# A change to a kernel

A Trainium2 kernel in raw Bass. Each change is traced through the code before it is run; then its result is given, and at the end why.

## The kernel

This version passes the check below. Parts that the changes do not touch are left out, as marked.

~~~python
from contextlib import ExitStack
import concourse.bass as bass
from concourse import mybir
ALU = mybir.AluOpType
ACT = mybir.ActivationFunctionType
F32 = mybir.dt.float32
F16 = mybir.dt.float16
I32 = mybir.dt.int32
AX_X = mybir.AxisListType.X
P = 128
B = 4
S = 256
T = 2
C = 512
CD = 96
KT = C // P
# ... lines 17 to 19 left out
FF = 4
# ... lines 21 to 26 left out
SEL0 = 64
SEL1 = 96
VW = DH1 + 1
# ... lines 30 to 36 stand in the diff
        "ident": 3.46, "down0": 0.76, "q1_ln": 5.19, "q1_xn": 5.34, "q1_xT": 1.66, "q1": 9.34, "k1": 2.61,
        "bounce": 9.52, "sT": 0.08, "oT": (4.08, 0.82), "aT": (3.6, 0.93), "y0": (3.23, 1.35), "v0": (4.7, 1.22),
        "k0": (-3.25, 0.76), "q0_ln": -6.62, "q0_xn": -1.88, "q0_xT": -0.3, "q0": (0.99, 0.95), "v1": 0.3,
        "zeros": -0.77, "wipe": -3.06, "init": (1.9, 2.63), "stack": 2.57, "rows": 3.42},
    1: {"max": (1.92, 0.8), "av": (1.04, 0.72), "f_ln": 1.67, "f_xn": 10.53, "f_xT": -6.55, "up0": (1.44, 0.53),
# ... lines 42 to 49 left out
SHIFTED = {
# ... lines 51 to 116 left out
    (7, 'place'): 12.22, (7, 'q1'): 12.16, (7, 'q1_ln'): 10.64, (7, 'q1_xT'): 16.15, (7, 'q1_xn'): 1.87,
    (7, 'rank'): 10.22, (7, 'round'): 2.49, (7, 'route'): 19.43, (7, 'rows'): 0.8, (7, 'sT'): 3.64,
    (7, 'send'): 24.75, (7, 'shares'): 16.74, (7, 'slope'): 9.45, (7, 'split'): (-0.51, 1.6), (7, 'stack'): 4.54,
    (7, 'stage'): (1.81, 1.72), (7, 'up0'): (-2.99, 0.88), (7, 'v1'): 0.87, (7, 'y0'): (-2.38, 1.92),
# ... lines 121 to 130 stand in the diff
        heads = H0 if it < B else H1
        if place >= heads:
            it, place = it + 1, place - heads
        placed.append((it, place, len(placed), step))
    first = [("init", 0), ("warm", 10), ("ln", "q0", 0), ("split_w", 0), ("cT", 0), ("warm", 6), ("xn", "q0", 0), ("k0", 0, 0), ("warm", 4), ("xT", "q0", 0), ("k0", 0, 1), ("k0", 0, 2), ("k0", 0, 3),
# ... lines 136 to 146 left out
    for it in range(2 * B):
        layer, b = it // B, it % B
        heads = H0 if layer == 0 else H1
        at = PLACES[layer]
        def step(name, *what, n=0):
            place = SHIFTED.get((it, name), at[name])
# ... lines 153 to 221 left out
        if it == 2 * B - 2:
# ... lines 223 to 225 left out
            for name in ("route", "shares", "compare", "rank", "best", "count", "place", "weights", "send", "fetch"):
                step(name, name, 0)
            for q in range(GROUPS):
                step("gT", "gT", 0, q, n=q)
    order = [what for _, _, _, what in sorted(placed)]
# ... lines 231 to 239 stand in the diff
                ("xT", "q1", b), ("q1", b), ("y1", b), ("ln", "ex", b), ("xn", "ex", b), ("xT", "ex", b), ("logits", b)]
        at = [order.index(what) for what in turn]
        assert at == sorted(at), turn
    return order
# ... lines 244 to 254 left out
def build(nc, t, out):
    ctx = ExitStack()
    with ctx:
        def sb(name, shape, dt=F32):
            return ctx.enter_context(nc.sbuf_tensor(name, shape, dt))
        def sem(name):
            return ctx.enter_context(nc.semaphore(name))
        def sems(name, n):
            return [sem(f"{name}{i}") for i in range(n)]
        ident = sb("ident", [P, P])
        x_sb = sb("x_sb", [P, B * T, P])
        cT = sb("cT", [CD, 2, B * C], F16)
# ... lines 267 to 295 left out
        v0 = sb("v0", [P, 2, KT, H0 * DH0])
        VR = VW * H1 + 32 - VW
        v1 = v0[:, 0, :, :].rearrange("p k n -> p (k n)")[:, 0:2 * KT * VR].rearrange("p (b k n) -> p b k n", b=2, k=KT)
        stage = v0[:, 1, 0:2, :]
        probs = sb("probs", [P, 8, KT * S])
# ... lines 301 to 303 left out
        xT = sb("xT", [P, 2, S])
        late = kS[:, 0, :, :].rearrange("p h n -> p (h n)").bitcast(F32)
        room = kx[:, :, :, :].rearrange("p s m n -> p (s m n)").bitcast(F32)
        at = [0]
        def part(n, dt=F32):
            n = -(-n * (2 if dt is F16 else 4) // 4)
            at[0] += n
            v = room[:, at[0] - n:at[0]]
            return v if dt is F32 else v.bitcast(dt)
# ... lines 313 to 335 left out
        taken, takenT0 = late[:, 0:SLOTS * WIDE], late[:, SLOTS * WIDE:SLOTS * (WIDE + P)].bitcast(F16)
        taken = taken.rearrange("p (t n) -> p t n", n=WIDE)
        before = part(P, F16)
        all_ones = part(P, F16)
        expert_id = part(2 * SLOTS).bitcast(I32).rearrange("p (i t) -> p i t", i=2)
# ... lines 341 to 346 stand in the diff
            return xe[:, i, :] if i < NT else rows1[:, i - NT, 0:P]
        gs = sb("gs", [P, 4, NT])
        tri = sb("tri", [P, E, E])
# ... lines 350 to 353 left out
        psums = sb("psums", [P, 4, S])
        mrow = sb("mrow", [4, S], F16)
        sg = probs[:, 0, :].rearrange("p (a b) -> p a b", a=2)
        hp = probs[:, 1, :].rearrange("p (a b) -> p a b", a=2)
# ... lines 358 to 363 stand in the diff
                  for v in (takenT0, probs[:, 5:7, :].rearrange("p i n -> p (i n)")[:, 0:SLOTS * P].bitcast(F16))]
        p_sc = ctx.enter_context(nc.psum_tensor("p_sc", [P, 2, 512], F32))
        p_o = ctx.enter_context(nc.psum_tensor("p_o", [P, 2, 512], F32))
        p_misc = ctx.enter_context(nc.psum_tensor("p_misc", [P, 4, 512], F32))
        d_in = [nc.dram_tensor(f"slots_in{i}", (SLOTS * P, (P, WIDE)[i]), F32).ap() for i in range(2)]
        d_out = nc.dram_tensor("slots_out", (SLOTS * P, P), F32).ap()
        d_rows = nc.dram_tensor("token_rows", (3 + 2 * NT * P + SLOTS * P, P), F32).ap()
# ... lines 371 to 373 left out
        ld_wk0, ld_w0, ld_wc, ld_w1, ld_w2 = (sem(f"ld_{n}") for n in ("wk0", "w0", "wc", "w1", "w2"))
        wc_hi, wc_split, c_hi = sem("wc_hi"), sem("wc_split"), sem("c_hi")
        ld_stage = sems("ld_stage", 2)
        stage_free = sem("stage_free")
        stack_copied = sem("stack_copied")
        warm_set = sem("warm_set")
        const_pe, zero_kb, stack_init = sem("const_pe"), sem("zero_kb"), sem("stack_init")
        misc_full = sems("misc_full", 4)
        misc_free = sems("misc_free", 4)
        ln_var, ln_rstd, ln_xn = sem("ln_var"), sem("ln_rstd"), sem("ln_xn")
        k_hi, q_hi = sem("k_hi"), sem("q_hi")
        kA_landed, qA_landed = sems("kA_landed", 2), sems("qA_landed", 2)
        kB_landed, qB_landed = sem("kB_landed"), sem("qB_landed")
        kS_landed, qS_landed = sems("kS_landed", 2), sems("qS_landed", 2)
        k_bounced, q_bounced = sem("k_bounced"), sem("q_bounced")
        rows_set = sem("rows_set")
        sc_full, sc_free = sems("sc_full", 2), sems("sc_free", 2)
        sums_set = sem("sums_set")
        av_done, o_free = sem("av_done"), sem("o_free")
        f0b1_set, breaks, nodes, hidden = sem("f0b1_set"), sem("breaks"), sem("nodes"), sem("hidden")
        gate_dif, gate_exp, ex_kept = sem("gate_dif"), sem("gate_exp"), sem("ex_kept")
        mask_set, slots_set, experts_set = sem("mask_set"), sem("slots_set"), sem("experts_set")
        zeroed, sent, taken_hi = sem("zeroed"), sem("sent"), sem("taken_hi")
        ld_taken = sems("ld_taken", GROUPS)
        gu_full, sg_done, hp_done, hT_full, hh_done, hl_done = (sem(n) for n in ("gu_full", "sg_done", "hp_done", "hT_full", "hh_done", "hl_done"))
# ... lines 399 to 404 stand in the diff
        dve_chain, pool_chain = sem("dve_chain"), sem("pool_chain")
        stored = sem("stored")
# ... lines 407 to 415 stand in the diff
                pe.wait_ge(misc_free[bank], use - 1)
            misc[key] = (bank, use)
            return p_misc[:, bank, :], misc_full[bank]
        def misc_wait(eng, key):
            bank, use = misc[key]
            eng.wait_ge(misc_full[bank], use)
            return p_misc[:, bank, :], misc_free[bank]
        def misc_done(eng, key):
            bank, use = misc[key]
            eng.wait_ge(misc_free[bank], use)
# ... lines 426 to 433 left out
        def _(pe):
            def transposes(key, parts):
                ps, full = misc_take(pe, key)
                at = 0
# ... lines 438 to 441 left out
                last.then_inc(full, 1)
            def context(b):
# ... lines 444 to 448 left out
            def warm(n):
# ... lines 450 to 452 left out
            def keys0(b, m):
# ... lines 454 to 457 left out
                ps, full = misc_take(pe, ("k0", b, m))
                for i, (ws, cs) in enumerate(((0, 0), (1, 0), (0, 1))):
                    last = pe.matmul(ps, wc[:, ws, m * P:(m + 1) * P], cT[:, cs, b * C:(b + 1) * C], start=(i == 0), stop=(i == 2))
                last.then_inc(full, 1)
            def values0(b, kt):
                if b == 0 and kt == 0:
                    pe.wait_ge(wc_split, 2)
                ps, full = misc_take(pe, ("v0", b, kt))
# ... lines 466 to 468 left out
                last.then_inc(full, 1)
            def xt(kind, b):
# ... lines 471 to 473 left out
            def queries0(b, i):
# ... lines 475 to 478 left out
                ps, full = misc_take(pe, ("q0", b, i))
# ... lines 480 to 482 left out
                last.then_inc(full, 1)
            def maxima(layer, b, h):
# ... lines 485 to 495 left out
                for i in range(T):
                    ps, full = misc_take(pe, ("max", layer, b, h, i))
                    pe.matmul(ps, q[:, i * P:(i + 1) * P], k, start=True, stop=True).then_inc(full, 1)
            def rows(layer, b, g):
# ... lines 500 to 503 left out
            def scores(layer, b, h):
# ... lines 505 to 564 left out
            def project0(b, i):
# ... lines 566 to 568 left out
                ps, full = misc_take(pe, ("y0", b, i))
# ... lines 570 to 572 left out
            def up0(b, i):
                n = norms.index(("f", b))
                misc_done(pe, ("xT", "f", b))
                ps, full = misc_take(pe, ("h0", b, i))
# ... lines 577 to 579 left out
                last.then_inc(full, 1)
            def down0(b):
                pe.wait_ge(hidden, b + 1)
                ps, full = misc_take(pe, ("z0", b))
# ... lines 584 to 588 left out
                last.then_inc(full, 1)
            def keys1(b):
                if b == 0:
                    pe.wait_ge(ld_w2, 16 * 9)
                ps, full = misc_take(pe, ("k1", b))
                at = 2 * H0 * DH0
                for i, (ws, cs) in enumerate(((0, 0), (1, 0), (0, 1))):
                    last = pe.matmul(ps, wc[:, ws, at:at + P], cT[:, cs, b * C:(b + 1) * C], start=(i == 0), stop=(i == 2))
                last.then_inc(full, 1)
            def values1(b):
                ps, full = misc_take(pe, ("v1", b))
                at = 2 * H0 * DH0 + P
# ... lines 601 to 604 left out
                last.then_inc(full, 1)
            def queries1(b):
                n = norms.index(("q1", b))
                misc_done(pe, ("xT", "q1", b))
                ps, full = misc_take(pe, ("q1", b))
                pe.matmul(ps[:, 0:S], wq1[:, :], xT[:, n % 2, :], start=True, stop=True).then_inc(full, 1)
# ... lines 611 to 618 left out
            def up1(b):
                misc_done(pe, ("aT1", b))
                ps, full = misc_take(pe, ("h1", b))
                for f in range(2):
                    last = pe.matmul(ps[:, f * S:(f + 1) * S], f1w1[:, f * P:(f + 1) * P], aT[:, 0:S], start=True, stop=True)
                last.then_inc(full, 1)
            def down1(b):
                misc_done(pe, ("h1", b))
                ps, full = misc_take(pe, ("y1", b))
# ... lines 628 to 631 left out
                last.then_inc(full, 1)
            def logits(b):
                n = norms.index(("ex", b))
                misc_done(pe, ("xT", "ex", b))
                ps, full = misc_take(pe, ("logits", b))
                for i in range(T):
                    last = pe.matmul(ps[:, i * E:(i + 1) * E], xT[:, n % 2, i * P:(i + 1) * P], wg[:, :], start=True, stop=True)
                last.then_inc(full, 1)
            def count(half):
# ... lines 641 to 643 left out
                ps, full = misc_take(pe, ("count", half))
# ... lines 645 to 649 left out
                for i in range(NT):
                    last = pe.matmul(ps[:, NT * E:NT * E + E], all_ones[:, :], mask[:, i, :], start=(i == 0), stop=(i == NT - 1))
                last.then_inc(full, 1)
            def taken_t(half, q):
                pe.wait_ge(ld_taken[q], 16 * (half + 1))
                transposes(("gT", half, q), [taken[:, t, 0:P] for t in range(4 * q, min(4 * q + 4, SLOTS))])
# ... lines 656 to 662 stand in the diff
                    pe.wait_ge(experts_set, half + 1)
                misc_done(pe, ("gT", half, j // 4))
                chosen[k] = pe.value_load(expert_id[0:1, half, j:j + 1], min_val=0, max_val=E - 1)
                if k == 0:
                    pe.wait_ge(stage_free, 3 * E)
                    ring["short"] = True
                    for i in range(2):
                        pe.wait_ge(misc_free[i], ring[i])
# ... lines 671 to 673 left out
                at = slice(j * P, (j + 1) * P)
# ... lines 675 to 679 left out
            def hidden_t(k):
# ... lines 681 to 684 left out
                    pe.wait_ge(hl_done, k - 1)
                for f in range(FF):
                    last = pe.transpose(p_o[:, k % 2, f * P:(f + 1) * P], hp[:, k % 2, f * P:(f + 1) * P], ident[:, :])
# ... lines 688 to 693 stand in the diff
                    pe.matmul(ps[:, 0:2 * P], hh[:, k % 2, 0, f * P:(f + 1) * P], w, start=(f == 0), stop=False)
                for f in range(FF):
                    w = ew2[:, bass.ds(chosen[k], 1), f, 0, :].rearrange("p e n -> p (e n)")
# ... lines 697 to 703 stand in the diff
            for kind, *at in order:
                if kind in steps:
                    steps[kind](*at)
        @block.vector
        def _(dve):
            chain = [0]
            def link(ins):
                chain[0] += 1
                ins.then_inc(dve_chain, 1)
                dve.wait_ge(dve_chain, chain[0])
# ... lines 714 to 736 left out
            def split_w(n):
                cols = slice(0, H0 * DH0) if n == 0 else slice(H0 * DH0, None)
                dve.wait_ge(wc_hi, n + 1)
                dve.tensor_tensor(wc[:, 1, cols], wc_in[:, cols], wc[:, 0, cols], ALU.subtract).then_inc(wc_split, 1)
            def context(b):
                dve.wait_ge(c_hi, b + 1)
                ps, free = misc_wait(dve, ("cT", b))
                cols = slice(b * C, (b + 1) * C)
                dve.tensor_tensor(cT[:, 1, cols], ps[0:CD, :], cT[:, 0, cols], ALU.subtract).then_inc(free, 1)
            def keys0(b, m):
                dve.wait_ge(k_hi, b * M0 + m + 1)
                ps, free = misc_wait(dve, ("k0", b, m))
                dve.tensor_tensor(kx[:, 1, m, :], ps, kx[:, 0, m, :], ALU.subtract).then_inc(free, 1)
            def queries0(b, i):
                dve.wait_ge(q_hi, b * 2 + i + 1)
                ps, free = misc_wait(dve, ("q0", b, i))
                dve.tensor_tensor(qx[:, 1, 2 * i:2 * i + 2, :].rearrange("p m n -> p (m n)"), ps,
                                  qx[:, 0, 2 * i:2 * i + 2, :].rearrange("p m n -> p (m n)"), ALU.subtract).then_inc(free, 1)
            def maxima(layer, b, h):
# ... lines 756 to 758 left out
            def init(n):
# ... lines 760 to 763 left out
            def rows(layer, b, g):
# ... lines 765 to 773 left out
            def heads_t(b, i):
                ps, free = misc_wait(dve, ("oT", b, i))
                dve.tensor_tensor(a0[:, :].rearrange("p (h d) -> p h d", h=H0), ps.rearrange("p (h d) -> p h d", h=H0),
                                  rden[:, i, 0:H0].unsqueeze(2).broadcast_to([P, H0, DH0]), ALU.mult).then_inc(free, 1)
            def add_to_x(b, key, bias, tiles=slice(0, T)):
# ... lines 779 to 781 left out
                dve.tensor_tensor(biased, ps[:, 0:n * P].rearrange("p (a b) -> p a b", a=n),
                                  bias.unsqueeze(1).broadcast_to([P, n, P]), ALU.add).then_inc(free, 1)
# ... lines 784 to 838 left out
            def heads_t1(b, i):
# ... lines 840 to 842 left out
                dve.tensor_tensor(a0[:, i * P:(i + 1) * P].rearrange("p (h d) -> p h d", h=H1), cols[:, :, 0:DH1],
                                  rden[:, i, :].unsqueeze(2).broadcast_to([P, H1, DH1]), ALU.mult).then_inc(free, 1)
# ... lines 845 to 852 left out
            def route(half):
# ... lines 854 to 856 left out
                def wide(v):
                    return v.unsqueeze(2).broadcast_to([P, NT, E])
                link(dve.tensor_reduce(top, logit, AX_X, ALU.max))
                dve.tensor_tensor(dif, logit, wide(top), ALU.subtract).then_inc(gate_dif, 1)
            def shares(half):
# ... lines 862 to 867 left out
            def compare(half):
# ... lines 869 to 876 left out
            def rank(half):
# ... lines 878 to 883 left out
            def best(half):
# ... lines 885 to 891 left out
            def place(half):
                tiles, first, end, part = (tiles_of[:, i, :] for i in range(4))
# ... lines 894 to 897 left out
                ps, free = misc_wait(dve, ("count", half))
# ... lines 899 to 902 left out
                dve.scalar_tensor_tensor(pos, first.unsqueeze(1).broadcast_to([P, NT, E]), float(P),
                                         ps[:, 0:NT * E].rearrange("p (i e) -> p i e", i=NT), ALU.mult, ALU.add).then_inc(free, 1)
# ... lines 905 to 911 left out
                dve.tensor_scalar(slot_id[:, half, :, :], slot[:, 0:2, :], 1.0, None, ALU.subtract).then_inc(slots_set, 1)
# ... lines 913 to 917 left out
            def weights(half):
                slotted, this, other = (lg[:, i, :, :] for i in (7, 8, 1))
                link(dve.tensor_tensor(this, slotted, slot[:, 1, :].unsqueeze(2).broadcast_to([P, NT, E]), ALU.is_equal))
                link(dve.tensor_tensor(this, this, comb[:, :, :], ALU.mult))
# ... lines 922 to 927 stand in the diff
                at = slice(4 * q * P, min(4 * q + 4, SLOTS) * P)
                dve.tensor_tensor(takenT[half][:, 1, at], ps[:, 0:at.stop - at.start], takenT[half][:, 0, at], ALU.subtract).then_inc(free, 1)
            def numbers():
                dve.wait_ge(consts_set, 1)
# ... lines 932 to 937 stand in the diff
            def destinations():
                for q in range(GROUPS):
                    dve.wait_ge(ld_taken[q], 16 * 2)
                link(dve.tensor_tensor(is_first[:, :], taken[:, :, P + 1], slot_number[:, :], ALU.is_equal))
# ... lines 942 to 947 stand in the diff
                    dve.wait_ge(hT_full, k - 1)
                dve.tensor_tensor(hp[:, k % 2, :], sg[:, k % 2, :], p_sc[:, k % 2, :], ALU.mult).then_inc(hp_done, 1)
            def low(k):
                dve.wait_ge(hh_done, k + 1)
                dve.tensor_tensor(hh[:, k % 2, 1, :], p_o[:, k % 2, :], hh[:, k % 2, 0, :], ALU.subtract).then_inc(hl_done, 1)
            def result(k):
                dve.wait_ge(y_half, k + 1)
                if 4 <= k < SLOTS + 4:
                    dve.wait_ge(y_kept[k % 4], 16 * (k // 4))
                elif k >= 4:
                    dve.wait_ge(y_sent[k % 4], 16 * sent_of(k - 4))
                ps, free = misc_wait(dve, ("ym", k))
                dve.tensor_tensor(y_sb[:, k % 4, :], ps[:, 0:P], y_low[:, k % 2, :], ALU.add).then_inc(free, 1)
            def mix(half, i):
                if half == 0:
                    dve.wait_ge(picked[i], 16 * 2)
# ... lines 964 to 966 left out
                for s in range(2):
                    rows = picks[half][:, s if half == 0 else 1 - s, i, :]
                    last = dve.scalar_tensor_tensor(tokens, rows, share[:, half, s, i:i + 1], tokens, ALU.mult, ALU.add)
                    if s == 0:
                        link(last)
                last.then_inc(mixed, 1)
            dve.memset(warm_in.bitcast(F32), 0.0).then_inc(warm_set, 1)
# ... lines 974 to 980 stand in the diff
        @block.scalar
        def _(act):
# ... lines 983 to 985 left out
            def split_w(n):
# ... lines 987 to 995 left out
            def context(b):
                ps, _free = misc_wait(act, ("cT", b))
                act.copy(cT[:, 0, b * C:(b + 1) * C], ps[0:CD, :]).then_inc(c_hi, 1)
            def keys0(b, m):
                if b and m == 0:
                    stacked(act, b)
                ps, _free = misc_wait(act, ("k0", b, m))
                act.copy(kx[:, 0, m, :], ps).then_inc(k_hi, 1)
            def values0(b, kt):
                copy_out(v0[:, b % 2, kt, :], ("v0", b, kt))
            def xt(kind, b):
                n = norms.index((kind, b))
                copy_out(xT[:, n % 2, :], ("xT", kind, b), lambda ps: ps[:, 0:S])
            def queries0(b, i):
                if b and i == 0:
                    stacked(act, b)
                ps, _free = misc_wait(act, ("q0", b, i))
                act.copy(qx[:, 0, 2 * i:2 * i + 2, :].rearrange("p m n -> p (m n)"), ps).then_inc(q_hi, 1)
            def rows(layer, b, g):
# ... lines 1015 to 1018 left out
            def softmax(layer, b, h):
# ... lines 1020 to 1023 left out
                for half in range(2):
# ... lines 1025 to 1027 left out
                    act.activation(probs[:, h % 8, half * 512:(half + 1) * 512], p_sc[:, half, :], ACT.Exp,
                                   scale=(DH0 if layer == 0 else DH1) ** -0.5).then_inc(sc_free[half], 1)
            def outputs(layer, b, g, c):
# ... lines 1031 to 1049 left out
            def nodes_at(b):
                G, Y1 = (fixed[b // 2][:, i, :] for i in (2, 3))
                act.wait_ge(breaks, b + 1)
                act.activation(Y1, G, ACT.Gelu, bias=node_bias[:, 1:2], scale=1 / FIX).then_inc(nodes, 1)
                act.wait_ge(nodes, 2 * b + 1)
                act.activation(G, G, ACT.Gelu, bias=node_bias[:, 0:1], scale=1 / FIX).then_inc(nodes, 1)
            def keys1(b):
# ... lines 1057 to 1061 left out
                act.activation(kx[:, 0, 0, :], ps, ACT.Identity, bias=bk1[:, 0:1]).then_inc(k_hi, 1)
            def queries1(b):
# ... lines 1064 to 1068 left out
                act.activation(qx[:, 0, 0, :], ps[:, 0:S], ACT.Identity, bias=bq1[:, 0:1]).then_inc(q_hi, 1)
# ... lines 1070 to 1075 left out
            def shares(half):
                act.wait_ge(gate_dif, half + 1)
                act.activation(lg[:, 2, :, :], lg[:, 1, :, :], ACT.Exp).then_inc(gate_exp, 1)
            def taken_t(half, q):
                at = slice(4 * q * P, min(4 * q + 4, SLOTS) * P)
                ps, _free = misc_wait(act, ("gT", half, q))
                if half == 1 and q == 0:
                    act.wait_ge(av_done, 6 * B)
                act.copy(takenT[half][:, 0, at], ps[:, 0:at.stop - at.start]).then_inc(taken_hi, 1)
            def gated(k):
# ... lines 1086 to 1090 left out
                act.activation(sg[:, k % 2, :], p_misc[:, k % 2, :], ACT.Silu).then_inc(sg_done, 1)
            def high(k):
                act.wait_ge(hT_full, k + 1)
                if k >= 2:
                    misc_wait(act, ("ym", k - 2))
                act.copy(hh[:, k % 2, 0, :], p_o[:, k % 2, :]).then_inc(hh_done, 1)
            def result(k):
                ps, _free = misc_wait(act, ("ym", k))
# ... lines 1099 to 1105 stand in the diff
                if kind in steps:
                    steps[kind](*at)
        @block.gpsimd
        def _(pool):
            chain = [0]
            def link(ins):
                chain[0] += 1
                ins.then_inc(pool_chain, 1)
                pool.wait_ge(pool_chain, chain[0])
# ... lines 1115 to 1123 left out
            def init(n):
# ... lines 1125 to 1143 left out
            def sums(b, h):
# ... lines 1145 to 1150 left out
                tiles = [probs[:, h % 8, kt * S:(kt + 1) * S] for kt in range(KT)]
                link(pool.tensor_tensor(psums[:, h % 4, :], tiles[0], tiles[1], ALU.add))
                link(pool.tensor_tensor(psums[:, h % 4, :], psums[:, h % 4, :], tiles[2], ALU.add))
                pool.tensor_tensor(psums[:, h % 4, :], psums[:, h % 4, :], tiles[3], ALU.add).then_inc(sums_set, 1)
                pool.wait_ge(sums_set, u + 1)
# ... lines 1156 to 1162 stand in the diff
                        pool.wait_ge(sent, 16 * 2 * (half * NT + i))
# ... lines 1164 to 1179 stand in the diff
                    pool.wait_ge(dest_set, 1)
                pool.indirect_dma_start(d_rows, bass.IndirectOffsetOnAxis(ap=dest[:, k - SLOTS:k - SLOTS + 1], axis=0),
                                        y_sb[:, k % 4, :], None).then_inc(y_sent[k % 4], 16)
# ... lines 1183 to 1191 left out
            def split(c):
                w, e = (c % 2, c // 2) if c < 2 * E else (2, c - 2 * E)
                pool.wait_ge(ld_stage[c % 2], 16 * (c // 2 + 1))
                if w < 2:
                    high, low, whole = ew[w][:, e, 0, :], ew[w][:, e, 1, :], stage[:, c % 2, :]
                else:
                    high, low, whole = ew2[:, e, :, 0, :], ew2[:, e, :, 1, :], stage[:, c % 2, :].rearrange("p (f n) -> p f n", f=FF)
                link(pool.tensor_copy(high, whole))
                pool.tensor_tensor(low, whole, high, ALU.subtract).then_inc(stage_free, 1)
# ... lines 1201 to 1210 left out
            steps = {"ln": norm, "sum": sums, "init": init, "send": send, "consts": consts, "pick": pick, "dn": to_tokens, "split": split}
# ... lines 1212 to 1215 left out
        def _(sp):
# ... lines 1217 to 1222 left out
            sp.dma_start(x_sb[:, 0:T, :], x_in[:, 0, :, :]).then_inc(ld_x[0], 16)
            sp.dma_start(wq0[:, :], t["L0_xattn_Wq"]).then_inc(ld_w0, 16)
            sp.dma_start(wc_in[:, H0 * DH0:2 * H0 * DH0], t["L0_xattn_Wv"]).then_inc(ld_wc, 16)
            for i, name in enumerate(("L1_xattn_Wk", "L1_xattn_Wv")):
                at = 2 * H0 * DH0 + i * P
                sp.dma_start(wc_in[:, at:at + P], t[name]).then_inc(ld_wc, 16)
            sp.dma_start(raw[:, KT:, :], t["ctx_768"][1:B].rearrange("b (k p) d -> p (b k) d", p=P)).then_inc(ld_c[1], 16)
            sp.dma_start(x_sb[:, T:, :], t["x"][1:B].rearrange("b (i p) d -> p (b i) d", p=P)).then_inc(ld_x[1], 16)
            def stack0(b):
                def part(dst, src, i, low, landed):
                    sp.dma_start(dst[:, b % 2, i::2, :], src[64 * i:64 * i + 64, low, :, :]).then_inc(landed, 16)
# ... lines 1234 to 1248 left out
            def bounce(b):
# ... lines 1250 to 1254 left out
            def stack1(b):
# ... lines 1256 to 1259 left out
                for i in range(2):
                    heads = slice(8 * i, 8 * i + 8)
                    for scr, dst, landed in ((dk, kS, kS_landed), (dq, qS, qS_landed)):
# ... lines 1263 to 1269 stand in the diff
                misc_done(sp, ("z0", 1))
                sp.wait_ge(stack_init, 5)
                sp.dma_start(kS[3 * DH1:P, 1, :, :], kS[3 * DH1:P, 0, :, :]).then_inc(stack_copied, 16)
            experts = [t["L1_ffn_W1"], t["L1_ffn_W3"], t["L1_ffn_W2"].rearrange("e (f p) d -> e p f d", p=P)]
            def stage_in(c):
# ... lines 1275 to 1285 left out
            def fetch(half):
# ... lines 1287 to 1289 left out
                for q in range(GROUPS):
# ... lines 1291 to 1293 left out
                    sp.dma_start(taken[:, tiles, 0:(P, WIDE)[half]],
                                 d_in[half].rearrange("(t p) n -> p t n", p=P)[:, tiles, :]).then_inc(ld_taken[q], 16)
            def keep(k):
                if k >= SLOTS:
                    return
# ... lines 1299 to 1317 stand in the diff
                sp.dma_start(wo0[:, :, :], t["L0_xattn_Wo"].rearrange("(m p) n -> p m n", p=P)).then_inc(ld_w1, 16)
                sp.dma_start(f0w1[:, :], t["L0_ffn_w1"]).then_inc(ld_w1, 16)
                sp.dma_start(f0w2[:, :, :], t["L0_ffn_w2"].rearrange("(m p) n -> p m n", p=P)).then_inc(ld_w1, 16)
# ... lines 1321 to 1323 left out
                for dst, src in ((wq1, "L1_xattn_Wq"), (f1w1, "L1_xattn_W1"),
                                 (wg, "L1_ffn_Wg"), (f1b1, "L1_xattn_b1"), (bq1, "L1_xattn_bq"), (bk1, "L1_xattn_bk")):
                    sp.dma_start(dst[:, :], t[src]).then_inc(ld_w2, 16)
# ... lines 1327 to 1337 stand in the diff
def kernel(**inputs):
    import numpy as _np
    import concourse.bacc as _bacc
# ... lines 1341 to 1344 left out
    for name in _INS:
# ... lines 1346 to 1348 left out
        if name in ("L1_xattn_Wq", "L1_xattn_bq", "L1_xattn_Wk", "L1_xattn_bk"):
            axis = 0 if a.shape[1] == 1 else 1
# ... lines 1351 to 1358 left out
~~~

## The check

Each version is built for the chip and then run in the instruction-level simulator with its race detector on. The run must end, and the outputs must be finite and agree with the reference within bounds. A version can fail by a data race, a semaphore race, a deadlock, NaN or inf, wrong values, a read of memory that it has not written, or a refusal by the build. The simulator fills memory that was never written with NaN and refuses most reads of bytes that still belong to an earlier tile.

## Change 1, to the kernel above

~~~diff
--- before.py
+++ after.py
@@ -30,7 +30,9 @@
 NT = B * T // 2
 SLOTS = 2 * NT + E - 1
 GROUPS = -(-SLOTS // 4)
-WIDE = P + 2
+WIDE = P + 4
+LATE = 4
+DIRECT = 2 * SLOTS - LATE
 PLACES = {
     0: {"max": (1.86, 0.79), "sum": -0.41, "av": (3.3, 0.77), "f_ln": -2.84, "f_xn": -2.17, "f_xT": 4.05,
         "up0": (1.6, 0.1), "round": 7.85, "floor": 1.73, "nodes": -2.0, "slope": 6.04, "interp": 1.03,
@@ -121,10 +123,9 @@
     (7, 'y1'): 9.74}
 REST = [(0.12, 'oT1', 3, 0), (0.72, 'oT1', 3, 1), (1.17, 'aT1', 3), (1.4, 'h1', 3), (1.55, 'y1', 3),
         (1.93, 'ln', 'ex', 3), (2.05, 'xn', 'ex', 3), (3.06, 'xT', 'ex', 3), (3.27, 'logits', 3),
-        (3.63, 'compare', 1), (3.68, 'rank', 1), (31.7, 'route', 1), (31.71, 'shares', 1), (31.72, 'best', 1), (31.73, 'weights', 1),
+        (3.63, 'compare', 1), (3.68, 'rank', 1), (3.52, 'route', 1), (3.7, 'shares', 1), (4.55, 'best', 1), (4.86, 'weights', 1), (27.3, 'tags'),
         (4.79, 'count', 1), (4.84, 'place', 1), (5.44, 'send', 1), (8.85, 'fetch', 1), (13.62, 'gT', 1, 0),
-        (15.75, 'gT', 1, 1), (17.72, 'gT', 1, 2), (18.76, 'gT', 1, 3), (17.5, 'pick', 0), (19.7, 'pick', 1), (21.7, 'pick', 2),
-        (23.7, 'pick', 3), (20.9, 'mix', 0, 0), (22.9, 'mix', 0, 1), (24.9, 'mix', 0, 2), (26.9, 'mix', 0, 3), (2.25, 'numbers'), (16.05, 'dest')]
+        (15.75, 'gT', 1, 1), (17.72, 'gT', 1, 2), (18.76, 'gT', 1, 3), (2.25, 'numbers'), (16.05, 'dest')]
 def schedule():
     placed = []
     def put(it, place, *step):
@@ -231,9 +232,15 @@
     placed = []
     for k in range(2 * SLOTS):
         placed += [(k, ("gu", k)), (k + 1.3, ("hT", k)), (k + 2.6, ("dn", k))]
+        if k >= DIRECT:
+            placed += [(k + 1.2, ("hot", k)), (k + 2.65, ("parts", k)), (k + 3.65, ("add", k))]
     placed += [(at, tuple(what)) for at, *what in REST]
+    placed += [(SLOTS + (2.3 if n < 2 else 2 * n - 0.35), ("pick", n // 2, n % 2)) for n in range(2 * NT)]
+    placed += [(SLOTS + at, ("mix", 0, i)) for i, at in enumerate((4.9, 8.7, 12.5, 15.2))]
+    placed += [(29.0, ("back",))]
+    placed += [(at, ("mix", 1, i)) for i, at in enumerate((30.4, 30.7, 31.4, 31.5))]
     order += [what for at, what in sorted(placed, key=lambda step: step[0])]
-    order += [("back",)] + [("mix", 1, i) for i in range(NT)]
+    order += [("final", i) for i in range(2)]
     for b in range(B):
         turn = [("y0", b, 1), ("ln", "f", b), ("xn", "f", b), ("xT", "f", b), ("up0", b, 0), ("up0", b, 1), ("round", b), ("floor", b),
                 ("nodes", b), ("slope", b), ("interp", b), ("ident", b), ("down0", b), ("ln", "q1", b), ("xn", "q1", b),
@@ -341,6 +348,9 @@
         slot_id = part(4 * NT).bitcast(I32).rearrange("p (h s t) -> p h s t", h=2, s=2)
         share = part(4 * NT).rearrange("p (h s t) -> p h s t", h=2, s=2)
         rows1 = part(NT * WIDE).rearrange("p (t n) -> p t n", n=WIDE)
+        two_shares, slot_share, share_gap = (part(NT * 2).rearrange("p (t s) -> p t s", s=2), part(LATE), part(LATE))
+        iota = sb("iota", [P, NT * P], F16)
+        late_slots = slice(SLOTS - LATE, SLOTS)
         slot_number, own_row, is_first = part(SLOTS), part(SLOTS), part(SLOTS)
         dest = part(SLOTS).bitcast(I32)
         def expert_rows(i):
@@ -358,6 +368,8 @@
         hh = probs[:, 2, :].bitcast(F16).rearrange("p (b s n) -> p b s n", b=2, s=2)
         y_low = probs[:, 3, 0:2 * P].rearrange("p (b n) -> p b n", b=2)
         y_sb = probs[:, 3, 2 * P:6 * P].rearrange("p (b n) -> p b n", b=4)
+        hot = psums[:, :, :].rearrange("p a n -> p (a n)").bitcast(F16).rearrange("p (i n) -> p i n", n=NT * P)
+        y_parts = probs[:, 3, 6 * P:8 * P].bitcast(F16).rearrange("p (b s n) -> p b s n", b=2, s=2)
         picks = [probs[:, 4, :].rearrange("p (s i n) -> p s i n", s=2, i=NT),
                  probs[:, 7, :].rearrange("p (i s n) -> p s i n", s=2, i=NT)]
         takenT = [v.rearrange("p (s n) -> p s n", s=2)
@@ -399,6 +411,7 @@
         y_half, y_set = sem("y_half"), sem("y_set")
         y_kept, picked = sems("y_kept", 4), sems("picked", NT)
         consts_set = sem("consts_set")
+        tags_set, hot_set, y_high, y_low_set, y_added, added = (sem(n) for n in ("tags_set", "hot_set", "y_high", "y_low_set", "y_added", "added"))
         dest_set, y_back = sem("dest_set"), sems("y_back", NT)
         y_sent = sems("y_sent", 4)
         mixed = sem("mixed")
@@ -407,9 +420,9 @@
         order = schedule()
         norms = [tuple(at) for kind, *at in order if kind == "ln"]
         misc = {}
-        ring = {"short": False, 0: 0, 1: 0, 2: 0, 3: 0}
+        ring = {"short": False, "direct": False, 0: 0, 1: 0, 2: 0, 3: 0}
         def misc_take(pe, key):
-            bank = len(misc) % 4 if not ring["short"] else 2 + len(misc) % 2
+            bank = len(misc) % 4 if not ring["short"] else 2 + len(misc) % 2 if not ring["direct"] else 2
             ring[bank] += 1
             use = ring[bank]
             if use > 1:
@@ -656,7 +669,16 @@
             def numbers():
                 pe.wait_ge(consts_set, 1)
                 ps, full = misc_take(pe, ("numbers",))
-                pe.matmul(ps[:, 0:SLOTS], before[:, :], all_ones[:, 0:SLOTS], start=True, stop=True).then_inc(full, 1)
+                pe.matmul(ps[:, 0:SLOTS], before[:, :], all_ones[:, 0:SLOTS], start=True, stop=True)
+                pe.matmul(ps[:, P:2 * P], all_ones[:, :], before[:, :], start=True, stop=True).then_inc(full, 1)
+            def add_direct(k):
+                pe.wait_ge(hot_set, k - DIRECT + 1)
+                pe.wait_ge(y_low_set, k - DIRECT + 1)
+                for i in range(NT):
+                    for s in range(2):
+                        last = pe.matmul(p_misc[:, 3, i * P:(i + 1) * P], hot[:, k - DIRECT, i * P:(i + 1) * P], y_parts[:, k % 2, s, :],
+                                         start=(k == DIRECT and i == s == 0), stop=(k == 2 * SLOTS - 1 and i == NT - 1 and s == 1))
+                last.then_inc(y_added, 1)
             def gate_up(k):
                 half, j = k // SLOTS, k % SLOTS
                 if j == 0:
@@ -688,6 +710,9 @@
                 last.then_inc(hT_full, 1)
             def down(k):
                 pe.wait_ge(hl_done, k + 1)
+                if k == DIRECT:
+                    ring["direct"] = True
+                    pe.wait_ge(misc_free[3], ring[3])
                 ps, full = misc_take(pe, ("ym", k))
                 for f in range(FF):
                     w = ew2[:, bass.ds(chosen[k], 1), f, :, :].rearrange("p e s n -> p (e s n)")
@@ -697,7 +722,7 @@
                     last = pe.matmul(ps[:, 0:P], hh[:, k % 2, 1, f * P:(f + 1) * P], w, start=False, stop=(f == FF - 1))
                 last.then_inc(full, 1)
             chosen = {}
-            steps = {"count": count, "numbers": numbers, "gT": taken_t, "hT": hidden_t, "warm": warm, "cT": context, "k0": keys0, "v0": values0, "xT": xt, "q0": queries0, "max": maxima, "rows": rows, "sc": scores,
+            steps = {"count": count, "numbers": numbers, "add": add_direct, "gT": taken_t, "hT": hidden_t, "warm": warm, "cT": context, "k0": keys0, "v0": values0, "xT": xt, "q0": queries0, "max": maxima, "rows": rows, "sc": scores,
                      "av": attend, "sT": sums_t, "oT": heads_t, "aT": heads_back, "y0": project0, "up0": up0, "down0": down0,
                      "k1": keys1, "v1": values1, "q1": queries1, "oT1": heads_t1, "aT1": heads_back1, "h1": up1, "y1": down1,
                      "logits": logits, "gu": gate_up, "dn": down}
@@ -922,6 +947,8 @@
                 link(dve.tensor_tensor(other, comb[:, :, :], this, ALU.subtract))
                 dve.tensor_reduce(share[:, half, 0, :], other, AX_X, ALU.add)
                 link(dve.tensor_reduce(share[:, half, 1, :], this, AX_X, ALU.add))
+                if half == 1:
+                    dve.tensor_copy(rows1[:, :, P + 2:P + 4].rearrange("p t s -> p s t"), share[:, half, :, :]).then_inc(tags_set, 1)
             def taken_t(half, q):
                 dve.wait_ge(taken_hi, half * GROUPS + q + 1)
                 ps, free = misc_wait(dve, ("gT", half, q))
@@ -932,6 +959,8 @@
                 ps, free = misc_wait(dve, ("numbers",))
                 link(dve.scalar_tensor_tensor(rows1[:, :, P], turn[:, 0:NT], float(P), ps[:, 0:NT], ALU.mult, ALU.add))
                 dve.tensor_scalar(rows1[:, :, P], rows1[:, :, P], 2.0, 2.0, ALU.mult, ALU.add)
+                for i in range(NT):
+                    dve.tensor_scalar(iota[:, i * P:(i + 1) * P], ps[:, P:2 * P], 2.0, 2.0 * (i * P + 1), ALU.mult, ALU.add)
                 dve.scalar_tensor_tensor(slot_number[:, :], turn[:, :], float(P), ps[:, 0:SLOTS], ALU.mult, ALU.add).then_inc(free, 1)
                 misc_done(dve, ("numbers",))
                 link(dve.tensor_scalar(own_row[:, :], slot_number[:, :], 2.0 * NT * P + 2, None, ALU.add))
@@ -942,6 +971,25 @@
                 link(dve.scalar_tensor_tensor(own_row[:, :], taken[:, :, P], 0.0, own_row[:, :], ALU.is_equal, ALU.mult))
                 link(dve.tensor_tensor(own_row[:, :], own_row[:, :], is_first[:, :], ALU.add))
                 dve.tensor_tensor(dest[:, :], taken[:, :, P], own_row[:, :], ALU.add).then_inc(dest_set, 1)
+            def tags():
+                first, second = (taken[:, late_slots, P + 2 + s] for s in range(2))
+                link(dve.tensor_tensor(share_gap[:, :], first, second, ALU.subtract))
+                link(dve.tensor_tensor(share_gap[:, :], is_first[:, late_slots], share_gap[:, :], ALU.mult))
+                link(dve.tensor_tensor(slot_share[:, :], second, share_gap[:, :], ALU.add))
+            def one_hot(k):
+                dve.tensor_scalar(hot[:, k - DIRECT, :], iota[:, :], taken[:, k - SLOTS, P:P + 1], None, ALU.is_equal).then_inc(hot_set, 1)
+            def y_low_part(k):
+                n = k - DIRECT
+                dve.wait_ge(y_high, n + 1)
+                dve.scalar_tensor_tensor(y_parts[:, k % 2, 1, :], y_sb[:, k % 4, :], slot_share[:, n:n + 1], y_parts[:, k % 2, 0, :],
+                                         ALU.mult, ALU.subtract).then_inc(y_low_set, 1)
+            def final(i):
+                if i == 0:
+                    dve.wait_ge(mixed, 2 * NT)
+                    dve.wait_ge(y_added, LATE)
+                half_of = slice(NT + 2 * i, NT + 2 * i + 2)
+                dve.tensor_tensor(x_sb[:, half_of, :], x_sb[:, half_of, :],
+                                  p_misc[:, 3, 2 * i * P:2 * (i + 1) * P].rearrange("p (t n) -> p t n", n=P), ALU.add).then_inc(added, 1)
             def product(k):
                 dve.wait_ge(sg_done, k + 1)
                 if k >= 2:
@@ -974,7 +1022,7 @@
             steps = {"split_w": split_w, "cT": context, "ln": norm, "xn": normed, "k0": keys0, "q0": queries0, "init": init, "max": maxima, "rows": rows, "sT": sums_t, "oT": heads_t,
                      "y0": project0, "round": rounded, "floor": floor, "slope": slope, "interp": interp, "ident": identity, "down0": add0,
                      "k1": keys1, "v1": values1, "q1": queries1, "oT1": heads_t1, "y1": add1, "logits": logits, "route": route, "shares": shares, "compare": compare, "rank": rank,
-                     "best": best, "place": place, "weights": weights, "numbers": numbers, "dest": destinations, "gT": taken_t, "gu": product, "hT": low, "dn": result, "mix": mix}
+                     "best": best, "place": place, "weights": weights, "numbers": numbers, "dest": destinations, "tags": tags, "hot": one_hot, "parts": y_low_part, "final": final, "gT": taken_t, "gu": product, "hT": low, "dn": result, "mix": mix}
             for kind, *at in order:
                 if kind in steps:
                     steps[kind](*at)
@@ -1099,7 +1147,15 @@
                 if k >= 2:
                     misc_done(act, ("ym", k - 2))
                 act.copy(y_low[:, k % 2, :], ps[:, P:2 * P]).then_inc(y_half, 1)
-            steps = {"split_w": split_w, "cT": context, "k0": keys0, "v0": values0, "xT": xt, "q0": queries0, "rows": rows, "sc": softmax, "av": outputs,
+            def y_high_part(k):
+                n = k - DIRECT
+                misc_done(act, ("ym", k))
+                if n == 0:
+                    act.wait_ge(hot_set, 1)
+                if n >= 2:
+                    act.wait_ge(y_added, n - 1)
+                act.activation(y_parts[:, k % 2, 0, :], y_sb[:, k % 4, :], ACT.Identity, scale=slot_share[:, n:n + 1]).then_inc(y_high, 1)
+            steps = {"parts": y_high_part, "split_w": split_w, "cT": context, "k0": keys0, "v0": values0, "xT": xt, "q0": queries0, "rows": rows, "sc": softmax, "av": outputs,
                      "aT": heads_back, "up0": up0, "nodes": nodes_at, "k1": keys1, "q1": queries1, "aT1": heads_back1, "h1": up1,
                      "shares": shares, "gT": taken_t, "gu": gated, "hT": high, "dn": result}
             for kind, *at in order:
@@ -1156,7 +1212,9 @@
             def send(half):
                 pool.wait_ge(slots_set, half + 1)
                 if half == 0:
-                    pool.wait_ge(zeroed, 32)
+                    pool.wait_ge(zeroed, 48)
+                else:
+                    pool.wait_ge(tags_set, 1)
                 rows = xe[:, 0:NT, :] if half == 0 else rows1
                 for i in range(NT):
                     if (half == 0 and i) or (half == 1 and i % 2 == 0):
@@ -1164,16 +1222,14 @@
                     for s in range(2):
                         pool.indirect_dma_start(d_in[half], bass.IndirectOffsetOnAxis(ap=slot_id[:, half, s, i:i + 1], axis=0),
                                                 rows[:, i, :], None).then_inc(sent, 16)
-            def pick(i):
-                for s in range(4):
-                    pool.wait_ge(y_kept[s], 16 * ((SLOTS + 3 - s) // 4))
-                if i:
-                    pool.wait_ge(picked[i - 1], 16 * 2)
-                for s in range(2):
-                    pool.indirect_dma_start(picks[0][:, s, i, :], None, d_out,
-                                            bass.IndirectOffsetOnAxis(ap=slot_id[:, 0, s, i:i + 1], axis=0)).then_inc(picked[i], 16)
+            def pick(i, s):
+                if i == s == 0:
+                    for n in range(4):
+                        pool.wait_ge(y_kept[n], 16 * ((SLOTS + 3 - n) // 4))
+                pool.indirect_dma_start(picks[0][:, s, i, :], None, d_out,
+                                        bass.IndirectOffsetOnAxis(ap=slot_id[:, 0, s, i:i + 1], axis=0)).then_inc(picked[i], 16)
             def to_tokens(k):
-                if k < SLOTS:
+                if not SLOTS <= k < DIRECT:
                     return
                 misc_done(pool, ("ym", k))
                 if k == SLOTS:
@@ -1263,7 +1319,7 @@
                         if dst is qS and i == 0:
                             sp.wait_ge(q_bounced, 32 * (b + 1))
                             if b == 1:
-                                sp.wait_ge(zeroed, 32)
+                                sp.wait_ge(zeroed, 48)
                         view = scr[b].rearrange("s (d h) n -> (s d) h n", h=H1)
                         sp.dma_start(dst[0:3 * DH1, b % 2, heads, :], view[:, heads, :]).then_inc(landed[i], 16)
             def zeros():
@@ -1299,19 +1355,26 @@
                 misc_done(sp, ("ym", k))
                 sp.dma_start(d_out.rearrange("(t p) n -> p t n", p=P)[:, k, :], y_sb[:, k % 4, :]).then_inc(y_kept[k % 4], 16)
             def back():
-                for k in range(2 * SLOTS - 4, 2 * SLOTS):
+                for k in range(DIRECT - 4, DIRECT):
                     sp.wait_ge(y_sent[k % 4], 16 * sent_of(k))
                 for i in range(NT):
                     sp.dma_start(picks[1][:, :, i, :], d_rows[2 + 2 * P * i:2 + 2 * P * (i + 1), :].rearrange("(p s) n -> p s n", s=2)).then_inc(y_back[i], 16)
+            def store_pair(i):
+                sp.wait_ge(added, i + 1)
+                half_of = slice(NT + 2 * i, NT + 2 * i + 2)
+                sp.dma_start(out.rearrange("b (i p) d -> p (b i) d", p=P)[:, half_of, :], x_sb[:, half_of, :]).then_inc(stored, 16)
             def store(half, i):
+                if half == 1:
+                    return
                 sp.wait_ge(mixed, half * NT + i + 1)
                 sp.dma_start(out.rearrange("b (i p) d -> p (b i) d", p=P)[:, half * NT + i, :], x_sb[:, half * NT + i, :]).then_inc(stored, 16)
             def wipe():
                 sp.wait_ge(stack_init, 4)
                 none = qS[:, 1, :, :].rearrange("p h n -> p (h n)").bitcast(F32)
-                for rows, wide in ((d_in[0], P), (d_in[1], WIDE)):
+                for rows, wide in ((d_in[0], P), (d_in[1], WIDE), (d_rows[2:2 + 2 * NT * P, :], P)):
+                    n = rows.shape[0] // P
                     sp.dma_start(rows.rearrange("(t p) n -> p t n", p=P),
-                                 none[:, 0:SLOTS * wide].rearrange("p (t n) -> p t n", n=wide)).then_inc(zeroed, 16)
+                                 none[:, 0:n * wide].rearrange("p (t n) -> p t n", n=wide)).then_inc(zeroed, 16)
             def rest_of_weights(n):
                 if n != 1:
                     return
@@ -1327,11 +1390,11 @@
                 sp.dma_start(f1w2[:, :, :], t["L1_xattn_W2"].rearrange("(m p) n -> p m n", p=P)).then_inc(ld_w2, 16)
                 sp.dma_start(bv1[:, :], row(t["L1_xattn_bv"])).then_inc(ld_w2, 16)
                 sp.dma_start(f1b2[:, :], row(t["L1_xattn_b2"])).then_inc(ld_w2, 16)
-            steps = {"stack0": stack0, "zeros": zeros, "bounce": bounce, "stack1": stack1, "stage": stage_in, "init": rest_of_weights, "wipe": wipe, "fetch": fetch, "dn": keep, "back": back, "mix": store}
+            steps = {"stack0": stack0, "zeros": zeros, "bounce": bounce, "stack1": stack1, "stage": stage_in, "init": rest_of_weights, "wipe": wipe, "fetch": fetch, "dn": keep, "back": back, "mix": store, "final": store_pair}
             for kind, *at in order:
                 if kind in steps:
                     steps[kind](*at)
-            sp.wait_ge(stored, 16 * B * T)
+            sp.wait_ge(stored, 16 * (NT + 2))
 _INS = ['x', 'ctx_768', 'L0_xattn_Wq', 'L0_xattn_Wk', 'L0_xattn_Wv', 'L0_xattn_Wo', 'L0_xattn_bo', 'L0_ffn_w1', 'L0_ffn_b1',
         'L0_ffn_w2', 'L0_ffn_b2', 'L1_xattn_Wq', 'L1_xattn_bq', 'L1_xattn_Wk', 'L1_xattn_bk', 'L1_xattn_Wv', 'L1_xattn_bv',
         'L1_xattn_W1', 'L1_xattn_b1', 'L1_xattn_W2', 'L1_xattn_b2', 'L1_ffn_Wg', 'L1_ffn_W1', 'L1_ffn_W2', 'L1_ffn_W3']
~~~

### Trace

1. Hunks in order.
   - `WIDE` becomes P+4 = 132. `LATE = 4` and `DIRECT = 2*SLOTS-4` are new.
   - `REST` moves `route/shares/best/weights` of half 1 early and adds `tags`. `schedule` places `hot`, `parts`, `add`, `pick`, `mix`, `back` and `final`.
   - New parts `two_shares`, `slot_share`, `share_gap`, and a new tensor `iota`. `hot` aliases `psums`, and `y_parts` aliases `probs[:,3,768:1024]`.
   - Six new semaphores. `ring` gains "direct", and `misc_take` gains bank 2 only.
   - PE: second matmul in `numbers`, `add_direct` into bank 3, a wait in `down`.
   - DVE: share tags in `rows1`, `iota`, `tags`, `one_hot`, `y_low_part`, `final`.
   - ACT: `y_high_part`.
   - Pool: `zeroed` 48, `tags_set`, split `pick`, `to_tokens` cut at `DIRECT`.
   - SP: `zeroed` 48, `back` range, `store_pair`, a wipe of `d_rows`, final wait 16*(NT+2).

2. Sizes. NT = 4. E is set in a left-out line. The old times and four `gT` groups fit E = 8, so SLOTS = 15, 2*SLOTS = 30, DIRECT = 26. Is `late` still large enough? It needs 15*(132+128) = 3900 floats. `kS[:,0]` with 16 heads of 512 fp16 is 4096 floats, so it fits. `none` is `qS[:,1]`, 16*256 fp16 = 2048 floats. The wipes take 1920, 1980 and 8*128 = 1024. All fit. `iota` adds 1 KiB, and the `room` parts grow by 24 floats. Their totals cannot be formed from the printed lines.

3. Schedule order for k = 26: `gu` 26, `hot` 27.2, `hT` 27.3, `tags` 27.3, `dn` 28.6, `parts` 28.65, `add` 29.65. For k = 29: `hot` 30.2, `dn` 31.6, `parts` 31.65, `add` 32.65. `final` is appended after everything. Each engine follows this one list. Does any wait look forward?
   - `y_high_part(28)` waits `y_added` >= 1, which is `add(26)` at 29.65, before 30.65.
   - `add_direct(k)` waits hot and low counts from earlier steps.
   - `down(27)` waits for bank 2 to be freed by `result(26)`, which is step `dn` 26.
   
   None points forward, so there is no cycle.

4. Banks. At `down(26)`, `ring["direct"] = True` and `pe.wait_ge(misc_free[3], ring[3])` come before `misc_take`. The last bank 3 `ym` is therefore freed by the DVE `result`, which itself follows ACT's read through `y_half`. Later `ym` takes use bank 2 with `use` counting on from `ring[2]`, each waiting for `use - 1`. `gate_up` uses banks 0 and 1. Bank 3 then belongs to PE until `final` waits `y_added` >= 4. No collision remains.

5. Accumulation. `start` holds only for k = 26, i = 0, s = 0. By the Trainium skill's PSUM page that clears the bits of the whole bank in the written quadrants. Columns 128..511 then get start=False matmuls onto clear bits, which overwrite. The s = 1 matmuls and k = 27..29 add. The outputs cover all 128 partitions, so the per-quadrant bits do no harm. This is right.

6. `numbers`: the second `start=True` clears bits, not the data at `ps[:,0:SLOTS]`, and nothing accumulates there. Column n of `all_ones.T @ before` is the column sum of `before`. The first matmul gives the same sum as row m, which is m. `iota` = 2n + 2(iP+1), at most 1024, is exact in fp16 and equals `rows1[:,:,P]` = 2(iP+p)+2. The bank is freed on the `slot_number` instruction, after the iota reads on the in-order DVE. `misc_done` follows before any use. An empty slot has tag 0, which matches no entry since the smallest is 2.

7. Share tags. `rows1[:, :, P+2:P+4]` viewed [p, s, t] receives `share[:,1]` of [P,2,4]. The second reduce is linked and the first precedes it. Pool waits `tags_set` >= 1 before sending half 1 (weights 4.86, send 5.44). Is the choice of share right? `dest = tag + is_first` puts a first slot in row s=1 of `picks[1]`, and `mix` pairs index `1 - s` with `share[s]`, so first means share 0. `tags` forms second + is_first*(first - second). The result is consistent. `late_slots` = 11..14 are slots 26..29. `destinations` already waited `ld_taken[q]` >= 32, and each link in `tags` waits.

8. `y_high_part`: `misc_done(act, ("ym", k))` waits for DVE's `result(k)`, so `y_sb` is in place. `slot_share` precedes that on DVE, 27.3 against 28.6. For reuse of `y_parts[k%2]` at k = 28, `y_added` >= 1 covers 26; at k = 29, >= 2 covers 27. DVE's low half waits `y_high`, so its write inherits that order. `y_sb` slots 26..29 are not rewritten. Old readers of `probs[:,3]` and `psums` ended in attention, whose results DVE and ACT consumed through the semaphores. The operands are fp32 [P,1] scalars and fp16 matmul inputs. These are legal.

9. DRAM rows. Direct slots no longer write `d_rows`, so `back` would read unwritten rows. The third wipe zeroes rows 2..1025, exactly the `back` range 2 + 256i up to 1026. Pool waits `zeroed` >= 48 before its first send, so its later row scatters follow the wipe. `back` waits `y_sent` for 22..25, one for each residue, covering 15..25. The other printed reader of `zeroed`, in `stack1`, is also raised to 48.

10. Picks. `pick(0,0)` at 17.3 follows `dn` 14 at 16.6 and waits every `y_kept` total. Pick n = 7 is at 28.65, before `mix(0,3)` at 30.2. n = 5 is at 24.65 before 27.5, and n = 3 at 20.65 before 23.7. Each `picked[i]` gets 32 in all, and the mix waits 32. Dropping `picked[i-1]` leaves disjoint destinations.

11. Moved gating. Half 1 now runs route 3.52, compare 3.63, rank 3.68, shares 3.7, best, count, place, weights. ACT's exp from `lg[1]` to `lg[2]` may overlap `compare` and `rank`. Whether those touch `lg[1]` or `lg[2]` stands in left-out lines. Printed uses of `lg[1]` as `other` are in `weights`, after shares. This remains a residual risk.

12. Finish. `final(0)` waits `mixed` >= 8 and `y_added` >= 4, then adds 256 columns to tiles 4 and 5. `final(1)` handles 6 and 7. `store_pair` waits `added`. The stores are 4 + 2 = 6, and the last wait is 16*6 = 96. The mixes of half 1 add zeros for direct slots, so nothing is counted twice.

13. Weighing: no printed line shows a fault. The riskiest new access is `add_direct` writing bank 3, closed by `pe.wait_ge(misc_free[3], ring[3])`. The open points are the `lg` scratch use in `compare`/`rank` and the space totals. The forecast is a pass.

Verdict before the run: it passes the check (chance of passing: 77 in 100).

### Result

The version passed the check.

## Why change 1 passed

A near version failed with a data race:

~~~text
RaceCondition: Single-core race (core 0)
WRITE(x_sb) without proper synchronization with prior op READ(x_sb) that updates stored to 64, but this WRITE only waited on stored >= 48. The prior op is SDMA packets on HWDGE queue of SP (qSPDynamicHW) engines 0,1,2,3,4,5,6,7,8,9,10,11,12,13,14,15 (#162 on engine 0).
Prior Instruction I-8754 :  SP DMACopy wait:S[mixed]>=4 out=[dt.float32@out_dram_set+49152:[[128, 128], [1, 128]]] in=[dt.float32@x_sb_set+384:[[1024, 128], [1, 128]]] queue=qSPDynamicHW mode=Copy oob_is_err=True cce_op=AluOpType.bypass single_packet=False ant_dge_precooked=True  update:S[stored]+=16
[cut]
~~~

From that version to this one:

~~~diff
--- before.py
+++ after.py
@@ -237,5 +237,5 @@
     placed += [(at, tuple(what)) for at, *what in REST]
     placed += [(SLOTS + (2.3 if n < 2 else 2 * n - 0.35), ("pick", n // 2, n % 2)) for n in range(2 * NT)]
-    placed += [(SLOTS + 4.9 + 3.8 * i, ("mix", 0, i)) for i in range(NT)]
+    placed += [(SLOTS + at, ("mix", 0, i)) for i, at in enumerate((4.9, 8.7, 12.5, 15.2))]
     placed += [(29.0, ("back",))]
     placed += [(at, ("mix", 1, i)) for i, at in enumerate((30.4, 30.7, 31.4, 31.5))]
~~~

The easiest place to break was the count in `mixed`. All `mix` steps increment this one semaphore, and SP's `store` waits `mixed >= half * NT + i + 1`. That value names tile i of half 0 only if the first four mixes in the list are `("mix", 0, 0)` to `("mix", 0, 3)`.

The line that keeps this is `enumerate((4.9, 8.7, 12.5, 15.2))`. With SLOTS = 15 (inferred, since E is not printed), the mixes of half 0 stand at 19.9, 23.7, 27.5 and 30.2, all before `("mix", 1, 0)` at 30.4.

The near version used `SLOTS + 4.9 + 3.8 * i`, which puts the last at 31.3, after the half-1 mixes at 30.4 and 30.7. The fourth increment then came from `("mix", 1, 0)`. The store with `wait:S[mixed]>=4`, reading `x_sb_set+384` (tile 3, as 3*128 = 384), could start before `("mix", 0, 3)` wrote that tile. The message names this DMA, I-8754. It names the other side only as a write of `x_sb`, so `("mix", 0, 3)` is the likely writer.

The deciding rule comes from the code: a threshold below the total on a shared counter, where every step adds the same amount, identifies a producer only by increment order. The message shows the missing order between store and write. A run of this version on the chip is not run.

The trace in hindsight. The pass was forecast with reasons that cover banks, accumulation, DRAM rows and picks, but the real risk was only half closed. Step 10 placed `("mix", 0, 3)` at 30.2 only to check it against its pick. Step 12 used only the total `mixed` >= 8. No step ran `store`'s waits of 1, 2, 3 and 4 against the order of the mixes, and step 3's check for forward waits did not take up this counter.

Step 2 rested on an inferred E, and step 11 on left-out lines of `compare` and `rank`. The clean result settles both doubts for the simulator: the space sufficed, and no race over the `lg` scratch was reported.

To carry over. When steps that increment one shared semaphore are given new places in a schedule, list them in their new order and check that each wait's threshold is still reached by the producer it stands for.
